# A change to a kernel

A Trainium2 kernel in raw Bass. Each change is traced through the code before it is run; then its result is given, and at the end why.

## The inputs

The reference program's inputs, by name, type and shape:

~~~text
x: float32 [32, 128, 128]
ctx_768: float32 [32, 77, 96]
g_xattn: float32 [1]
g_ffn: float32 [1]
L0_xattn_norm_g: float32 [128]
L0_xattn_norm_b: float32 [128]
L0_xattn_tnorm_g: float32 [96]
L0_xattn_tnorm_b: float32 [96]
L0_xattn_Wq: float32 [128, 128]
L0_xattn_bq: float32 [128]
L0_xattn_Wk: float32 [96, 128]
L0_xattn_bk: float32 [128]
L0_xattn_Wv: float32 [96, 128]
L0_xattn_bv: float32 [128]
L0_ffn_w_router: float32 [128, 8]
L0_ffn_w1: float32 [8, 128, 128]
L0_ffn_w2: float32 [8, 128, 128]
~~~

## The kernel

This version passes the check below. Parts that the changes do not touch are left out, as marked.

~~~python
from contextlib import ExitStack
import concourse.bass as bass
from concourse import mybir
ALU = mybir.AluOpType
ACT = mybir.ActivationFunctionType
AX = mybir.AxisListType
F32 = mybir.dt.float32
F32R = mybir.dt.float32r
BF16 = mybir.dt.bfloat16
F16 = mybir.dt.float16
U32 = mybir.dt.uint32
G = 4
PARTS = 3
TERMS = PARTS * PARTS
HEADS_S1 = [(0, 6), (6, 12), (12, 16)]
CH = 4
SLOTS = 4
EPS = 1e-5
def landed(s, par, dmas=1):
    return dmas * (8 * (s - par) + 16)
def at(steps, n, name):
    return len(steps) * n + steps.index(name) + 1
AB_USES = [
    (-1, "turn2"), (0, "s1c2"), (-1, "route2"), (1, "k"), (0, "mT2"), (1, "q"), (0, "s1a3"), (0, "s1b3"),
    (-1, "turn3"), (0, "s1c3"), (-1, "route3"), (1, "v"), (0, "mT3"), (-1, "gates"), (1, "s1a0"), (1, "s1b0"),
    (0, "turn0"), (1, "s1c0"), (0, "route0"), (1, "mT0"), (1, "s1a1"), (1, "s1b1"),
    (0, "turn1"), (1, "s1c1"), (0, "route1"), (1, "mT1"), (2, "ctxT"), (1, "s1a2"), (1, "s1b2"), (2, "xT"),
]
AB_SHIFT = {name: -shift for shift, name in AB_USES}
AB_HALF = len(AB_USES) // 2
def ab_order(step, tiles):
    return [name for shift, name in AB_USES if 0 <= step + shift < tiles]
STATS = ["ctx_stats", "x_stats", "ctx_moments", "x_moments"]
NORM = ["ctx_normed", "x_normed"]
NORM_P = ["cvar_eps", "crstd", "var_eps", "rstd"]
SPLIT = ["rest", "mid", "lo"]
MAXP = ["hi", "rest", "mid", "lo"]
POST = ["summed", "recip", "scaled", "x1", "stats", "moments", "normed"]
LATE = ["top", "x_lo"]
POST_P = ["var_eps", "rstd"]
GATE = ["diff", "index", "den", "idx_f", "eq1", "eq2", "second", "both", "gates"]
def flamingo_kernel(nc, x, ctx, g_xattn, g_ffn, norm_g, norm_b, tnorm_g, tnorm_b,
                    Wq, bq, Wk, bk, Wv, bv, w_router, w1, w2, out):
    B, T, D = x.shape
    N, L = ctx.shape[1:]
    E = w_router.shape[1]
    H = 16
    HD = D // H
    S = B // G
    GT = G * T
    QR = TERMS * HD
    Q_DMAS = 2 * PARTS - 1
    MR = QR + PARTS
    NC = H // CH
    VC = HD * PARTS + 1
    SCALE = float(HD) ** -0.5
    GATE_CUTS = (0, 2, 5, E)
    assert T == 128 and D == 128 and S % 2 == 0 and S >= 6 and E == 8
# ... lines 59 to 61 left out
    gates_dram = nc.dram_tensor("gates_scratch", [2, E, G, T], F32, kind="Internal").ap()
    with ExitStack() as stack:
        def sb(name, shape, dt=F32):
            return stack.enter_context(nc.sbuf_tensor(name, shape, dt))
        def sem(name):
            return stack.enter_context(nc.semaphore(name))
        def sems(name, n):
            return [sem(f"{name}{i}") for i in range(n)]
        ident = sb("ident", [128, 128])
# ... lines 71 to 83 left out
        w1_lo = sb("w1_lo", [D, E, D], F32R)
        w2s = sb("w2s", [D, E, D])
        vec = sb("vec", [128, 10])
        CONSTS, ONES, WEIGHTS = 11, 3, 4
        HW_WEIGHTS, POOL_WEIGHTS = 9, 3
        NG, NB_, BQ, BK, TG, TB, GX, GF, BQS = range(9)
        def col(i, n=128):
            return vec[0:n, i:i + 1]
        x_sb = sb("x_sb", [T, 2, G, D])
# ... lines 93 to 102 left out
        cnT = sb("cnT", [L + 1, G * N])
        q32 = sb("q32", [D, GT])
        k32 = sb("k32", [D, G * N])
        v32 = sb("v32", [N, G, D])
        q_rest = sb("q_rest", [D, GT])
        k_rest = sb("k_rest", [D, G * N])
        v_rest = sb("v_rest", [N, G, D])
        q_parts = sb("q_parts", [D, PARTS, GT], BF16)
        k_parts = sb("k_parts", [D, PARTS, G * N], BF16)
        qs = sb("qs", [MR, 2, H, GT], BF16)
        ks = sb("ks", [MR, 2, H, G * N], BF16)
        vs = sb("vs", [N, 2, G, H, VC], BF16)
        negm = sb("negm", [T, H])
        m_rest = sb("m_rest", [T, H])
        m_parts = sb("m_parts", [T, PARTS, H], BF16)
        mT = sb("mT", [PARTS * H, 2, T], BF16)
        LR = NC
        p32 = sb("p32", [N, LR, CH * T])
        p_hi = sb("p_hi", [N, LR, CH * T], F16)
        p_lo = sb("p_lo", [N, LR, CH * T], F16)
        o = sb("o", [T, D])
        rden = sb("rden", [T, H])
        x1 = sb("x1", [T, 2, G, D])
# ... lines 126 to 139 left out
        gates = sb("gates", [T, E, G])
# ... lines 141 to 145 left out
        def ps(name):
            return stack.enter_context(nc.psum_tensor(name, [128, 512], F32))
# ... lines 148 to 150 left out
        bank_c = ps("c")
        bank_ab = [ps("ab_0"), ps("ab_1")]
# ... lines 153 to 156 left out
        x_in, ctx_in, res_in = sems("x_in", 2), sems("ctx_in", 2), sems("res_in", 2)
        ab_ready, ab_taken = sems("ab_ready", 2), sems("ab_taken", 2)
        stats_d, norm_d, norm_p = sem("stats_d"), sem("norm_d"), sem("norm_p")
        split_q, split_k, split_v = sem("split_q"), sem("split_k"), sem("split_v")
        q_stacked, k_stacked = sems("q_stacked", 2), sems("k_stacked", 2)
        ones_made, ones_in = sem("ones_made"), sem("ones_in")
        max_d = sem("max_d")
        m_in = sems("m_in", G)
        s2_ready = sem("s2_ready")
        hi_done, p_done, lo_done = sem("hi_done"), sem("p_done"), sem("lo_done")
        pv_done = sem("pv_done")
        post_d, post_p, late_d = sem("post_d"), sem("post_p"), sem("late_d")
        gate_d, gate_e, gate_p = sem("gate_d"), sem("gate_e"), sem("gate_p")
        g_stored = sems("g_stored", 2)
        g_in = [sems(f"g_in{par}_", len(GATE_CUTS) - 1) for par in range(2)]
        xT_done, hi_k, hi_q, hi_v = sem("xT_done"), sem("hi_k"), sem("hi_q"), sem("hi_v")
        h_ready, u_done, hs_done, y_done = sem("h_ready"), sem("u_done"), sem("hs_done"), sem("y_done")
        y_added = sem("y_added")
        stored = sems("stored", 2)
        held_apart = sem("held_apart")
        block = stack.enter_context(nc.Block())
        def apart(eng):
            eng.sem_inc(held_apart, 1)
        def ab(s, name):
            step = s + AB_SHIFT[name]
            if isinstance(s, int):
                before = sum(len(ab_order(t, S)) for t in range(-2, step))
                k = before + ab_order(step, S).index(name)
                return k % 2, k // 2 + 1
            k = sum(len(ab_order(t, S)) for t in (-2, -1, 0)) - len(AB_USES) + ab_order(1, S).index(name)
            return k % 2, AB_HALF * step + k // 2 + 1
# ... lines 188 to 200 left out
        def slots(i, par, loop=False):
# ... lines 202 to 211 left out
        def exists(t, loop=False):
            return loop or 0 <= t < S
# ... lines 214 to 279 left out
            def step(i, par, loop=False):
                for j, near, nxt, third, ffn in slots(i, par, loop):
                    if j == 0 and nxt:
                        stack_k(i + 1, 1 - par, 0, loop)
                    if near[2]:
                        max_rows(*near[2])
                    if j == 0 and nxt:
                        stack_k(i + 1, 1 - par, 1, loop)
                        stack_k(i + 1, 1 - par, 2, loop)
                        for a in range(PARTS):
                            stack_q(i + 1, 1 - par, a, loop)
                        repeat_q(i + 1, 1 - par)
                        load_rows(i + 1, 1 - par, loop)
                    if j == 0 and third and (loop or i > -2):
                        load(i + 2, par, loop)
                    if j == 1 and exists(i - 2, loop):
                        store(i - 2, par)
                    if j == 1 and exists(i - 1, loop):
                        spread_gates(i - 1, 1 - par)
                    if j >= 1 and exists(i - 1, loop):
                        broadcast_gates(i - 1, 1 - par, j - 1)
# ... lines 301 to 304 left out
        def _(pe):
            def claim(s, name, loop=False):
                bank, n = ab(s, name)
                if loop or n > 1:
                    pe.wait_ge(ab_taken[bank], n - 1)
                return bank_ab[bank], ab_ready[bank]
# ... lines 311 to 350 left out
            def max_turn(s, par, j, loop=False):
                pe.wait_ge(max_d, at(MAXP, G * s + j, "lo"))
                p, ready = claim(s, f"mT{j}", loop)
                apart(pe)
                nc.tensor.transpose(p[:, :].bitcast(BF16)[0:PARTS * H, 0:T],
                                    m_parts[:, :, :].rearrange("t a h -> t (a h)"), ident_bf[:, :]).then_inc(ready, 1)
            def scoresT(s, par, j, c, loop=False):
                if not loop and (s, j, c) == (0, 0, 0):
                    pe.wait_ge(ones_in, 16 * 2)
                if c == 0:
                    pe.wait_ge(m_in[j], 16 * s + 16)
                m = NC * (G * s + j) + c
                if loop or m >= 2:
                    pe.wait_ge(p_done, m - 1)
                p = bank_s2[c % 2]
                for h in range(CH * c, CH * c + CH):
                    mm = nc.tensor.matmul(p[0:N, T * (h - CH * c):T * (h - CH * c + 1)],
                                          ks[:, par, h, N * j:N * j + N], qs[:, par, h, T * j:T * j + T],
                                          start=True, stop=True)
                mm.then_inc(s2_ready, 1)
            def values(s, par, j, c, loop=False):
                n = G * s + j
                m = NC * n + c
                if c == 0:
                    pe.wait_ge(split_v, at(SPLIT, s, "lo"))
                    if loop or n > 0:
                        pe.wait_ge(post_d, at(POST, n - 1, "recip"))
                pe.wait_ge(lo_done, m + 1)
                for h in range(CH * c, CH * c + CH):
                    k = T * (h - CH * c)
                    for part in (p_hi, p_lo):
                        mm = nc.tensor.matmul(bank_c[:, VC * h:VC * h + VC], part[:, c, k:k + T],
                                              vs[:, par, j, h, :], start=(h == 0 and part is p_hi),
                                              stop=(part is p_lo), skip_group_check=True)
                mm.then_inc(pv_done, 1)
            def turn(s, par, j, loop=False):
                pe.wait_ge(post_d, at(POST, G * s + j, "normed"))
                p, ready = claim(s, f"turn{j}", loop)
                nc.tensor.transpose(p[:, 0:T], xn2[:, :], ident[:, :]).then_inc(ready, 1)
            def route(s, par, j, loop=False):
                if not loop and (s, j) == (0, 0):
                    pe.wait_ge(experts_in, 16 * 3)
                pe.wait_ge(xT_done, G * s + j + 1)
                p, ready = claim(s, f"route{j}", loop)
                nc.tensor.matmul(p[:, 0:E], xT32[:, j % 2, :], wr[:, :], start=True, stop=True).then_inc(ready, 1)
            def gates_turn(s, loop=False):
                pe.wait_ge(gate_d, at(GATE, s, "gates"))
                p, ready = claim(s, "gates", loop)
                nc.tensor.transpose(p[0:G * E, 0:T], gates[:, :, :].rearrange("t e b -> t (e b)"),
                                    ident[:, :]).then_inc(ready, 1)
            def hidden(s, par, e, loop=False):
                if not loop and (s, e) == (0, 0):
# ... lines 403 to 423 left out
            def step(i, par, loop=False):
                for j, near, nxt, third, ffn in slots(i, par, loop):
                    sf, pf, pending, e = ffn
                    if near[-2]:
                        turn(*near[-2], loop)
                    if pending is not None:
                        output(sf, pf, pending, loop)
                    if near[2]:
                        scores(*near[2], 2, loop)
                    if near[-1]:
                        values(*near[-1], 3, loop)
                    if near[-2]:
                        route(*near[-2], loop)
                    if near[0]:
                        scoresT(*near[0], 1, loop)
                    if e[0] is not None:
                        hidden(sf, pf, e[0], loop)
                    if j == 0 and nxt:
                        project_keys(nxt[0], loop)
                    if e[1] is not None:
                        hidden(sf, pf, e[1], loop)
                    if near[0]:
                        scoresT(*near[0], 2, loop)
                    if j == 1 and nxt:
                        project_values(nxt[0], loop)
                    if near[2]:
                        max_turn(*near[2], loop)
                    if near[0]:
                        values(*near[0], 0, loop)
                    if j == 0 and nxt:
                        project_queries(nxt[0], loop)
                    if e[2] is not None:
                        hidden(sf, pf, e[2], loop)
                    if near[0]:
                        scoresT(*near[0], 3, loop)
                    if e[0] is not None:
                        output(sf, pf, e[0], loop)
                    if j == 1 and exists(i - 1, loop):
                        gates_turn(i - 1, loop)
                    if j == 3 and third:
                        transpose_ctx(third[0], loop)
                    if near[3]:
                        scores(*near[3], 0, loop)
                    if near[1]:
                        scoresT(*near[1], 0, loop)
                    if e[1] is not None:
                        output(sf, pf, e[1], loop)
                    if near[3]:
                        scores(*near[3], 1, loop)
                    if near[0]:
                        values(*near[0], 1, loop)
                    if j == 3 and third:
                        transpose_x(third[0], loop)
                    if near[0]:
                        values(*near[0], 2, loop)
            steps(pe, step)
        @block.scalar
        def _(act):
# ... lines 482 to 504 left out
            def evacuate_k(s, par, loop=False):
# ... lines 506 to 511 left out
                nc.scalar.activation(k32[:, :], bank_ab[bank][:, 0:G * N], ACT.Identity,
                                     bias=col(BK)).then_inc(ab_taken[bank], 1)
            def evacuate_q(s, par, loop=False):
                bank, n = ab(s, "q")
                act.wait_ge(ab_ready[bank], n)
                if loop or s > 0:
                    act.wait_ge(q_stacked[1 - par], landed(s - 1, 1 - par, Q_DMAS))
                nc.scalar.activation(q_parts[:, 0, :], bank_ab[bank][:, :], ACT.Identity,
                                     bias=col(BQS)).then_inc(hi_q, 1)
                nc.scalar.activation(q32[:, :], bank_ab[bank][:, :], ACT.Identity,
                                     bias=col(BQS)).then_inc(ab_taken[bank], 1)
            def evacuate_v(s, par, loop=False):
                bank, n = ab(s, "v")
                if loop or s >= 2:
                    act.wait_ge(pv_done, NC * G * (s - 1))
                act.wait_ge(ab_ready[bank], n)
                nc.scalar.activation(vs[:, par, :, :, 0:HD * PARTS].rearrange("n b h (d a) -> n a (b h) d", a=PARTS)[:, 0],
                                     bank_ab[bank][0:N, :].rearrange("n (c d) -> n c d", d=HD), ACT.Copy,
                                     scale=col(GX, N)).then_inc(hi_v, 1)
                if loop or s > 0:
                    act.wait_ge(split_v, at(SPLIT, s - 1, "rest"))
                nc.scalar.activation(v32[:, :, :].rearrange("n b d -> n (b d)"), bank_ab[bank][0:N, :], ACT.Copy,
                                     scale=col(GX, N)).then_inc(ab_taken[bank], 1)
            def evacuate_turned(s, par, j, loop=False):
                bank, n = ab(s, f"turn{j}")
                act.wait_ge(ab_ready[bank], n)
                nc.scalar.activation(xT32[:, j % 2, :], bank_ab[bank][:, 0:T], ACT.Copy).then_inc(xT_done, 1)
                nc.scalar.activation(x_hi[:, par, T * j:T * j + T], bank_ab[bank][:, 0:T],
                                     ACT.Copy).then_inc(ab_taken[bank], 1)
            def exponent(s, par, j, c, loop=False):
                m = NC * (G * s + j) + c
                act.wait_ge(s2_ready, m + 1)
                if loop or m >= LR:
                    act.wait_ge(pv_done, m - LR + 1)
                src = bank_s2[c % 2][0:N, :]
                nc.scalar.activation(p_hi[:, c, :], src, ACT.Exp).then_inc(hi_done, 1)
                nc.scalar.activation(p32[:, c, :], src, ACT.Exp).then_inc(p_done, 1)
            def square(s, e, loop=False):
                n = E * s + e
                act.wait_ge(u_done, n + 1)
                if loop or n >= 2:
                    act.wait_ge(y_done, n - 1)
                nc.scalar.activation(hs[:, e % 2, :], u[:, e % 2, :], ACT.Square).then_inc(hs_done, 1)
            def gate_exp(s):
                act.wait_ge(gate_d, at(GATE, s, "diff"))
                nc.scalar.activation(gt[:, 1, :], gt[:, 0, :], ACT.Exp).then_inc(gate_e, 1)
                nc.scalar.activation(gt[:, 2, :], gt[:, 0, :], ACT.Exp, scale=0.5).then_inc(gate_e, 1)
            for dst, src in ((col(NG), norm_g.rearrange("(n o) -> n o", o=1)),
                             (col(NB_), norm_b.rearrange("(n o) -> n o", o=1))):
                with nc.allow_non_contiguous_dma(reason="short vectors"):
                    act.dma_start(dst, src).then_inc(w_in, 16)
            act.wait_ge(w_in, 16 * HW_WEIGHTS)
            act.wait_ge(w_in_pool, 16 * POOL_WEIGHTS)
            nc.scalar.activation(vec[:, GX:GX + 2], vec[:, GX:GX + 2], ACT.Tanh).then_inc(tanh_done, 1)
            act.wait_ge(tanh_done, 1)
            act.wait_ge(w_made, WEIGHTS)
            def step(i, par, loop=False):
                for j, near, nxt, third, ffn in slots(i, par, loop):
                    sf, pf, pending, e = ffn
                    if near[0]:
                        exponent(*near[0], 1, loop)
                    if j == 1 and exists(i - 1, loop):
                        gate_exp(i - 1)
                    if j == 0 and nxt:
                        evacuate_k(*nxt, loop)
                    if j == 1 and nxt:
                        evacuate_v(*nxt, loop)
                    if e[0] is not None:
                        square(sf, e[0], loop)
                    if near[2]:
                        max_store(*near[2], loop)
                    if near[0]:
                        exponent(*near[0], 2, loop)
                    if e[1] is not None:
                        square(sf, e[1], loop)
                    if j == 0 and nxt:
                        evacuate_q(*nxt, loop)
                    if j == 3 and third:
                        evacuate_ctxT(third[0])
                    if near[0]:
                        exponent(*near[0], 3, loop)
                    if e[2] is not None:
                        square(sf, e[2], loop)
                    if j == 1 and exists(i - 1, loop):
                        gate_rows(i - 1)
                    if j == 3 and third:
                        evacuate_xT(third[0])
                    if near[-1]:
                        evacuate_turned(*near[-1], loop)
                    if near[1]:
                        exponent(*near[1], 0, loop)
            steps(act, step)
        @block.vector
        def _(dve):
            def stats(s, par, loop=False):
                dve.wait_ge(ctx_in[par], landed(s, par))
                for b in range(G):
                    ins = nc.vector.bn_stats(c_st[:, b, :], ctx_sb[:, par, b, :])
                ins.then_inc(stats_d, 1)
                yield
                dve.wait_ge(x_in[par], landed(s, par))
                for b in range(G):
                    ins = nc.vector.bn_stats(x_st[:, b, :], x_sb[:, par, b, :])
                ins.then_inc(stats_d, 1)
                yield
                dve.wait_ge(stats_d, at(STATS, s, "x_stats"))
                apart(dve)
                for b in range(G):
                    ins = nc.vector.bn_aggr(c_mv[:, b, :], c_st[:, b, :])
                ins.then_inc(stats_d, 1)
                for b in range(G):
                    ins = nc.vector.bn_aggr(x_mv[:, b, :], x_st[:, b, :])
                ins.then_inc(stats_d, 1)
                yield
# ... lines 626 to 643 left out
            def split(s, name, done, src, rest, parts):
                nc.vector.tensor_tensor(rest, src, parts[0], ALU.subtract).then_inc(done, 1)
                yield
                dve.wait_ge(done, at(SPLIT, s, "rest"))
                nc.vector.tensor_copy(parts[1], rest).then_inc(done, 1)
                yield
                dve.wait_ge(done, at(SPLIT, s, "mid"))
                nc.vector.tensor_tensor(parts[2], rest, parts[1], ALU.subtract).then_inc(done, 1)
                yield
            def split_keys(s, par, loop=False):
                bank, n = ab(s, "k")
                dve.wait_ge(ab_taken[bank], n)
                yield from split(s, "k", split_k, k32[:, :], k_rest[:, :], [k_parts[:, a, :] for a in range(PARTS)])
            def split_queries(s, par, loop=False):
                bank, n = ab(s, "q")
                dve.wait_ge(ab_taken[bank], n)
                yield from split(s, "q", split_q, q32[:, :], q_rest[:, :], [q_parts[:, a, :] for a in range(PARTS)])
            def split_values(s, par, loop=False):
                view = vs[:, par, :, :, 0:HD * PARTS].rearrange("n b h (d a) -> n a (b h) d", a=PARTS)
                v = v32[:, :, :].rearrange("n b (h d) -> n (b h) d", d=HD)
                rest = v_rest[:, :, :].rearrange("n b (h d) -> n (b h) d", d=HD)
                bank, n = ab(s, "v")
                dve.wait_ge(ab_taken[bank], n)
                yield from split(s, "v", split_v, v, rest, [view[:, a] for a in range(PARTS)])
            def maximum(s, par, j, loop=False):
                n = G * s + j
                for c, (h0, h1) in enumerate(HEADS_S1):
                    bank, k = ab(s, f"s1{'abc'[c]}{j}")
                    dve.wait_ge(ab_ready[bank], k)
                    nc.vector.tensor_reduce(negm[:, h0:h1],
                                            bank_ab[bank][:, 0:N * (h1 - h0)].rearrange("t (h n) -> t h n", n=N),
                                            AX.X, ALU.max, negate=True).then_inc(ab_taken[bank], 1)
                    yield
                for bank, k in {b: k for b, k in (ab(s, f"s1{u}{j}") for u in "abc")}.items():
                    dve.wait_ge(ab_taken[bank], k)
                nc.vector.tensor_copy(m_parts[:, 0, :], negm[:, :]).then_inc(max_d, 1)
                yield
                dve.wait_ge(max_d, at(MAXP, n, "hi"))
                nc.vector.tensor_tensor(m_rest[:, :], negm[:, :], m_parts[:, 0, :], ALU.subtract).then_inc(max_d, 1)
                yield
                dve.wait_ge(max_d, at(MAXP, n, "rest"))
                nc.vector.tensor_copy(m_parts[:, 1, :], m_rest[:, :]).then_inc(max_d, 1)
                yield
                dve.wait_ge(max_d, at(MAXP, n, "mid"))
                nc.vector.tensor_tensor(m_parts[:, 2, :], m_rest[:, :], m_parts[:, 1, :],
                                        ALU.subtract).then_inc(max_d, 1)
                yield
            def attended(s, par, j, loop=False):
                n = G * s + j
                dve.wait_ge(pv_done, NC * n + NC)
                view = bank_c[:, 0:VC * H].rearrange("t (h v) -> t h v", v=VC)
                nc.vector.tensor_reduce(o[:, :].rearrange("t (h d) -> t h d", d=HD),
                                        view[:, :, 0:HD * PARTS].rearrange("t h (d a) -> t h d a", a=PARTS),
                                        AX.X, ALU.add).then_inc(post_d, 1)
                nc.vector.reciprocal(rden[:, :].rearrange("t (h o) -> t h o", o=1),
                                     view[:, :, HD * PARTS:VC]).then_inc(post_d, 1)
                yield
                dve.wait_ge(post_d, at(POST, n, "recip"))
                nc.vector.tensor_tensor(o[:, :].rearrange("t (h d) -> t h d", d=HD),
                                        o[:, :].rearrange("t (h d) -> t h d", d=HD),
                                        rden[:, :].rearrange("t (h o) -> t h o", o=1).broadcast_to([T, H, HD]),
                                        ALU.mult).then_inc(post_d, 1)
                yield
                if j == 0:
                    dve.wait_ge(res_in[par], landed(s, par))
                    if loop or s >= 2:
                        dve.wait_ge(y_added, s - 1)
                dve.wait_ge(post_d, at(POST, n, "scaled"))
                nc.vector.tensor_tensor(x1[:, par, j, :], x_res[:, par, j, :], o[:, :], ALU.add).then_inc(post_d, 1)
                yield
                dve.wait_ge(post_d, at(POST, n, "x1"))
                nc.vector.bn_stats(st2[:, :], x1[:, par, j, :]).then_inc(post_d, 1)
                yield
                dve.wait_ge(post_d, at(POST, n, "stats"))
                apart(dve)
                nc.vector.bn_aggr(mv2[:, :], st2[:, :]).then_inc(post_d, 1)
                yield
            def normalise2(s, par, j):
                n = G * s + j
                dve.wait_ge(post_p, at(POST_P, n, "rstd"))
                nc.vector.tensor_scalar(xn2[:, :], x1[:, par, j, :], mv2[:, 0:1], rs2[:, 1:2], ALU.subtract,
                                        ALU.mult).then_inc(post_d, 1)
            def low_x(s, par, j):
                bank, k = ab(s, f"turn{j}")
# ... lines 728 to 774 left out
            def gated(s, par, e, loop=False):
# ... lines 776 to 781 left out
                nc.vector.scalar_tensor_tensor(out=u[:, e % 2, :], in0=bank_h[e % 2][:, :], scalar=0.0,
                                               in1=gb[:, par, e, :], op0=ALU.max, op1=ALU.mult).then_inc(u_done, 1)
            def finish(s, par, loop=False):
                dve.wait_ge(y_done, E * s + E)
                dve.wait_ge(stored[par], landed(s, par))
                nc.vector.tensor_tensor(y_out[:, par].rearrange("t b d -> t (b d)"),
                                        x1[:, par].rearrange("t b d -> t (b d)"), bank_y[:, :],
                                        ALU.add).then_inc(y_added, 1)
            def chained(*stages):
                for stage in stages:
                    yield from stage
            def take(stage, count=1):
                for _ in range(count):
                    next(stage, None)
            nc.vector.memset(ones[:, :], 1.0).then_inc(ones_made, 1)
            nc.vector.memset(cnT[L:L + 1, :], 1.0).then_inc(ones_made, 1)
            nc.vector.memset(vs[:, :, :, :, HD * PARTS:VC], 1.0).then_inc(ones_made, 1)
            take(stats(0, 0), 3)
            dve.wait_ge(w_in, 16 * HW_WEIGHTS)
            nc.vector.tensor_copy(wk[:, :].rearrange("c (d h) -> c d h", d=HD),
                                  wk_in[:, :].rearrange("c (h d) -> c d h", d=HD)).then_inc(w_made, 1)
            nc.vector.tensor_scalar(wq[:, :].rearrange("c (d h) -> c d h", d=HD),
                                    wq_in[:, :].rearrange("c (h d) -> c d h", d=HD), SCALE, None,
                                    ALU.mult).then_inc(w_made, 1)
            dve.wait_ge(w_in_pool, 16 * POOL_WEIGHTS)
            nc.vector.tensor_scalar(col(BQS), col(BQ), SCALE, None, ALU.mult).then_inc(w_made, 1)
            dve.wait_ge(const_made, CONSTS)
            nc.vector.tensor_copy(ident_bf[:, :], ident[:, :]).then_inc(w_made, 1)
            def prepare_experts():
                dve.wait_ge(experts_in, 16 * 3)
# ... lines 812 to 816 left out
                nc.vector.tensor_tensor(w1_lo[:, :, :], w1_in[:, :, :], w1_hi[:, :, :].bitcast(F32),
                                        ALU.subtract).then_inc(experts_made, 1)
            def step(i, par, loop=False):
                for j, near, nxt, third, ffn in slots(i, par, loop):
                    sf, pf, pending, e = ffn
                    none = iter(())
                    top_scores = maximum(*near[2], loop) if near[2] else none
                    post = attended(*near[-1], loop) if near[-1] else none
                    gates_now = j == 1 and exists(i - 1, loop)
                    gating = gate(i - 1) if gates_now else none
                    prepare = none
                    if j == 0 and nxt:
                        prepare = chained(split_keys(*nxt, loop), split_queries(*nxt, loop))
                    if j == 1 and nxt:
                        prepare = split_values(*nxt, loop)
                    if j == 2 and third and (loop or i > -2):
                        prepare = stats(*third, loop)
                    if j == 3 and third:
                        prepare = chained(normalise_ctx(*third, loop), normalise_x(*third, loop))
                    if j == 3 and not loop and i == -1:
                        prepare_experts()
                    take(top_scores)
                    take(top_scores)
                    take(top_scores)
                    if j == 1 and exists(i - 2, loop):
                        finish(sf, pf, loop)
                    take(post)
                    take(top_scores)
                    if near[-2]:
                        routed(*near[-2])
                    take(top_scores)
                    take(post)
                    if near[-2]:
                        low_x(*near[-2])
                    take(gating)
                    take(gating)
                    take(top_scores)
                    if e[0] is not None:
                        gated(sf, pf, e[0], loop)
                    take(gating)
                    take(post)
                    take(top_scores)
                    take(post)
                    take(gating)
                    take(gating)
                    take(prepare)
                    take(post)
                    take(prepare)
                    if e[1] is not None:
                        gated(sf, pf, e[1], loop)
                    if e[2] is not None:
                        gated(sf, pf, e[2], loop)
                    take(prepare)
                    take(prepare)
                    take(gating)
                    take(gating)
                    take(prepare)
                    take(gating)
                    take(prepare)
                    if near[-1]:
                        normalise2(*near[-1])
                    take(prepare, 9)
            steps(dve, step)
        @block.gpsimd
        def _(pool):
            def norm_rstd(s, which):
                pool.wait_ge(stats_d, at(STATS, s, f"{which}_moments"))
                apart(pool)
                n, mv, k, scale, eps, names = {"ctx": (N, c_mv, 0, 1.0, EPS, ("cvar_eps", "crstd")),
                                               "x": (T, x_mv, 2, 1.0 + EPS, EPS * EPS, ("var_eps", "rstd"))}[which]
                nc.gpsimd.tensor_scalar(nrm[0:n, k, :], mv[:, :, 1], scale, eps, ALU.mult, ALU.add).then_inc(norm_p, 1)
                pool.wait_ge(norm_p, at(NORM_P, s, names[0]))
                nc.gpsimd.tensor_tensor(nrm[0:n, k + 1, :], nrm[0:n, k, :], neg_half[0:n, :],
                                        ALU.pow).then_inc(norm_p, 1)
            def low_part(s, par, j, c):
                m = NC * (G * s + j) + c
                pool.wait_ge(hi_done, m + 1)
                pool.wait_ge(p_done, m + 1)
                nc.gpsimd.tensor_tensor(p_lo[:, c, :], p32[:, c, :], p_hi[:, c, :],
                                        ALU.subtract).then_inc(lo_done, 1)
            def rstd(s, par, j):
                n = G * s + j
                pool.wait_ge(post_d, at(POST, n, "moments"))
                apart(pool)
                nc.gpsimd.tensor_scalar(rs2[:, 0:1], mv2[:, 1:2], EPS, None, ALU.add).then_inc(post_p, 1)
                pool.wait_ge(post_p, at(POST_P, n, "var_eps"))
                nc.gpsimd.tensor_tensor(rs2[:, 1:2], rs2[:, 0:1], neg_half[:, 0:1], ALU.pow).then_inc(post_p, 1)
            def gate_roots(s):
                pool.wait_ge(gate_d, at(GATE, s, "den"))
                nc.gpsimd.tensor_tensor(gt[:, 4, :], gt[:, 3, :], neg_half[:, :], ALU.pow).then_inc(gate_p, 1)
            def load_experts():
                for dst, src in ((w1_in[:, :, :], w1.rearrange("e c d -> c e d")),
                                 (w2_in[:, :, :], w2.rearrange("e d c -> d e c")), (wr[:, :], w_router)):
                    pool.dma_start(dst, src).then_inc(experts_in, 16)
            nc.gpsimd.memset(ident[:, :], 0.0).then_inc(const_made, 1)
            pool.wait_ge(const_made, 1)
            nc.gpsimd.affine_select(out=ident[:, :], in_=ident[:, :], compare_op=ALU.not_equal, fill=1.0, base=0,
                                    pattern=[[-1, 128]], channel_multiplier=1).then_inc(const_made, 1)
            nc.gpsimd.memset(neg_half[:, :], -0.5).then_inc(const_made, 1)
            for e in range(E):
                nc.gpsimd.memset(iota[:, :, e], float(e)).then_inc(const_made, 1)
            for dst, src in ((col(BQ), bq.rearrange("(h d o) -> d h o", d=HD, o=1)),
                             (col(GX), g_xattn.rearrange("(n o) -> n o", o=1).broadcast_to([128, 1])),
                             (col(GF), g_ffn.rearrange("(n o) -> n o", o=1).broadcast_to([128, 1]))):
                with nc.allow_non_contiguous_dma(reason="short vectors"):
                    pool.dma_start(dst, src).then_inc(w_in_pool, 16)
            for par in range(2):
                nc.gpsimd.memset(y_out[:, par, :, :], 0.0).then_inc(stored[par], 16)
            def step(i, par, loop=False):
                for j, near, nxt, third, ffn in slots(i, par, loop):
                    if not loop and (i, j) == (-1, 0):
                        load_experts()
                    if j == 3 and third:
                        norm_rstd(third[0], "ctx")
                    if near[0]:
                        low_part(*near[0], 0)
                    if j == 3 and third:
                        norm_rstd(third[0], "x")
                    if j == 1 and exists(i - 1, loop):
                        gate_roots(i - 1)
                    if near[0]:
                        low_part(*near[0], 1)
                    if near[-1]:
                        rstd(*near[-1])
                    if near[0]:
                        low_part(*near[0], 2)
                    if near[0]:
                        low_part(*near[0], 3)
            steps(pool, step)
_INS = ["x", "ctx_768", "g_xattn", "g_ffn", "L0_xattn_norm_g", "L0_xattn_norm_b", "L0_xattn_tnorm_g",
        "L0_xattn_tnorm_b", "L0_xattn_Wq", "L0_xattn_bq", "L0_xattn_Wk", "L0_xattn_bk", "L0_xattn_Wv",
        "L0_xattn_bv", "L0_ffn_w_router", "L0_ffn_w1", "L0_ffn_w2"]
def kernel(**inputs):
# ... lines 950 to 955 left out
    for name in _INS:
        a = _np.ascontiguousarray(inputs[name])
        arrays[f"in_{name}_dram"] = a
        args.append(nc.dram_tensor(f"in_{name}_dram", a.shape, _mybir.dt.from_np(a.dtype), kind="ExternalInput").ap())
    args.append(nc.dram_tensor("out_0_dram", tuple(inputs["x"].shape), _mybir.dt.float32, kind="ExternalOutput").ap())
# ... lines 961 to 964 left out
~~~

## The check

Each version is built for the chip and then run in the instruction-level simulator with its race detector on. The run must end, and the outputs must be finite and agree with the reference within bounds. A version can fail by a data race, a semaphore race, a deadlock, NaN or inf, wrong values, a read of memory that it has not written, or a refusal by the build. The simulator fills memory that was never written with NaN and refuses most reads of bytes that still belong to an earlier tile.

## Change 1, to the kernel above

~~~diff
--- before.py
+++ after.py
@@ -21,10 +21,10 @@
 def at(steps, n, name):
     return len(steps) * n + steps.index(name) + 1
 AB_USES = [
-    (-1, "turn2"), (0, "s1c2"), (-1, "route2"), (1, "k"), (0, "mT2"), (1, "q"), (0, "s1a3"), (0, "s1b3"),
-    (-1, "turn3"), (0, "s1c3"), (-1, "route3"), (1, "v"), (0, "mT3"), (-1, "gates"), (1, "s1a0"), (1, "s1b0"),
-    (0, "turn0"), (1, "s1c0"), (0, "route0"), (1, "mT0"), (1, "s1a1"), (1, "s1b1"),
-    (0, "turn1"), (1, "s1c1"), (0, "route1"), (1, "mT1"), (2, "ctxT"), (1, "s1a2"), (1, "s1b2"), (2, "xT"),
+    (-1, "turn2"), (0, "s1c2"), (-1, "route2"), (-1, "o3"), (1, "k"), (0, "mT2"), (1, "q"), (0, "s1a3"), (0, "s1b3"),
+    (-1, "turn3"), (0, "s1c3"), (-1, "route3"), (0, "o0"), (1, "v"), (0, "mT3"), (-1, "gates"), (1, "s1a0"), (1, "s1b0"),
+    (0, "turn0"), (1, "s1c0"), (0, "route0"), (0, "o1"), (1, "mT0"), (1, "s1a1"), (1, "s1b1"),
+    (0, "turn1"), (1, "s1c1"), (0, "route1"), (0, "o2"), (1, "mT1"), (2, "ctxT"), (1, "s1a2"), (1, "s1b2"), (2, "xT"),
 ]
 AB_SHIFT = {name: -shift for shift, name in AB_USES}
 AB_HALF = len(AB_USES) // 2
@@ -35,7 +35,7 @@
 NORM_P = ["cvar_eps", "crstd", "var_eps", "rstd"]
 SPLIT = ["rest", "mid", "lo"]
 MAXP = ["hi", "rest", "mid", "lo"]
-POST = ["summed", "recip", "scaled", "x1", "stats", "moments", "normed"]
+POST = ["recip", "x1", "stats", "moments", "normed"]
 LATE = ["top", "x_lo"]
 POST_P = ["var_eps", "rstd"]
 GATE = ["diff", "index", "den", "idx_f", "eq1", "eq2", "second", "both", "gates"]
@@ -52,7 +52,9 @@
     Q_DMAS = 2 * PARTS - 1
     MR = QR + PARTS
     NC = H // CH
-    VC = HD * PARTS + 1
+    VC = 2 * HD
+    VT = 2 * VC
+    CHUNK_HEADS = [[H // 2 * (c // 2) + 2 * i + c % 2 for i in range(CH)] for c in range(NC)]
     SCALE = float(HD) ** -0.5
     GATE_CUTS = (0, 2, 5, E)
     assert T == 128 and D == 128 and S % 2 == 0 and S >= 6 and E == 8
@@ -103,23 +105,20 @@
         cnT = sb("cnT", [L + 1, G * N])
         q32 = sb("q32", [D, GT])
         k32 = sb("k32", [D, G * N])
-        v32 = sb("v32", [N, G, D])
         q_rest = sb("q_rest", [D, GT])
         k_rest = sb("k_rest", [D, G * N])
-        v_rest = sb("v_rest", [N, G, D])
         q_parts = sb("q_parts", [D, PARTS, GT], BF16)
         k_parts = sb("k_parts", [D, PARTS, G * N], BF16)
         qs = sb("qs", [MR, 2, H, GT], BF16)
         ks = sb("ks", [MR, 2, H, G * N], BF16)
-        vs = sb("vs", [N, 2, G, H, VC], BF16)
+        vs = sb("vs", [N, 2, G, H, VT])
         negm = sb("negm", [T, H])
         m_rest = sb("m_rest", [T, H])
         m_parts = sb("m_parts", [T, PARTS, H], BF16)
         mT = sb("mT", [PARTS * H, 2, T], BF16)
         LR = NC
         p32 = sb("p32", [N, LR, CH * T])
-        p_hi = sb("p_hi", [N, LR, CH * T], F16)
-        p_lo = sb("p_lo", [N, LR, CH * T], F16)
+        oT = sb("oT", [CH * VT, 2 * T])
         o = sb("o", [T, D])
         rden = sb("rden", [T, H])
         x1 = sb("x1", [T, 2, G, D])
@@ -157,19 +156,18 @@
         x_in, ctx_in, res_in = sems("x_in", 2), sems("ctx_in", 2), sems("res_in", 2)
         ab_ready, ab_taken = sems("ab_ready", 2), sems("ab_taken", 2)
         stats_d, norm_d, norm_p = sem("stats_d"), sem("norm_d"), sem("norm_p")
-        split_q, split_k, split_v = sem("split_q"), sem("split_k"), sem("split_v")
+        split_q, split_k = sem("split_q"), sem("split_k")
         q_stacked, k_stacked = sems("q_stacked", 2), sems("k_stacked", 2)
-        ones_made, ones_in = sem("ones_made"), sem("ones_in")
+        ones_made, ones_in, v_ones = sem("ones_made"), sem("ones_in"), sem("v_ones")
         max_d = sem("max_d")
         m_in = sems("m_in", G)
         s2_ready = sem("s2_ready")
-        hi_done, p_done, lo_done = sem("hi_done"), sem("p_done"), sem("lo_done")
-        pv_done = sem("pv_done")
+        p_done, pv_done, o_taken = sem("p_done"), sem("pv_done"), sem("o_taken")
         post_d, post_p, late_d = sem("post_d"), sem("post_p"), sem("late_d")
         gate_d, gate_e, gate_p = sem("gate_d"), sem("gate_e"), sem("gate_p")
         g_stored = sems("g_stored", 2)
         g_in = [sems(f"g_in{par}_", len(GATE_CUTS) - 1) for par in range(2)]
-        xT_done, hi_k, hi_q, hi_v = sem("xT_done"), sem("hi_k"), sem("hi_q"), sem("hi_v")
+        xT_done, hi_k, hi_q, v_done = sem("xT_done"), sem("hi_k"), sem("hi_q"), sem("v_done")
         h_ready, u_done, hs_done, y_done = sem("h_ready"), sem("u_done"), sem("hs_done"), sem("y_done")
         y_added = sem("y_added")
         stored = sems("stored", 2)
@@ -363,8 +361,8 @@
                 if loop or m >= 2:
                     pe.wait_ge(p_done, m - 1)
                 p = bank_s2[c % 2]
-                for h in range(CH * c, CH * c + CH):
-                    mm = nc.tensor.matmul(p[0:N, T * (h - CH * c):T * (h - CH * c + 1)],
+                for i, h in enumerate(CHUNK_HEADS[c]):
+                    mm = nc.tensor.matmul(p[0:N, T * i:T * i + T],
                                           ks[:, par, h, N * j:N * j + N], qs[:, par, h, T * j:T * j + T],
                                           start=True, stop=True)
                 mm.then_inc(s2_ready, 1)
@@ -372,17 +370,26 @@
                 n = G * s + j
                 m = NC * n + c
                 if c == 0:
-                    pe.wait_ge(split_v, at(SPLIT, s, "lo"))
+                    bank, k = ab(s, "v")
+                    pe.wait_ge(v_done, s + 1)
+                    pe.wait_ge(ab_taken[bank], k)
+                    if not loop and n == 0:
+                        pe.wait_ge(v_ones, ONES)
                     if loop or n > 0:
-                        pe.wait_ge(post_d, at(POST, n - 1, "recip"))
-                pe.wait_ge(lo_done, m + 1)
-                for h in range(CH * c, CH * c + CH):
-                    k = T * (h - CH * c)
-                    for part in (p_hi, p_lo):
-                        mm = nc.tensor.matmul(bank_c[:, VC * h:VC * h + VC], part[:, c, k:k + T],
-                                              vs[:, par, j, h, :], start=(h == 0 and part is p_hi),
-                                              stop=(part is p_lo), skip_group_check=True)
+                        pe.wait_ge(o_taken, n)
+                pe.wait_ge(p_done, m + 1)
+                r = T * (c // 2)
+                for i, h in enumerate(CHUNK_HEADS[c]):
+                    mm = nc.tensor.matmul(bank_c[VT * i:VT * i + VT, r:r + T], vs[:, par, j, h, :],
+                                          p32[:, c, T * i:T * i + T], start=(c == 0), stop=(c % 2 == 1),
+                                          skip_group_check=True)
                 mm.then_inc(pv_done, 1)
+            def turn_heads(s, par, j, loop=False):
+                pe.wait_ge(o_taken, G * s + j + 1)
+                p, ready = claim(s, f"o{j}", loop)
+                for r in range(2):
+                    mm = nc.tensor.transpose(p[:, T * r:T * r + T], oT[:, T * r:T * r + T], ident[:, :])
+                mm.then_inc(ready, 1)
             def turn(s, par, j, loop=False):
                 pe.wait_ge(post_d, at(POST, G * s + j, "normed"))
                 p, ready = claim(s, f"turn{j}", loop)
@@ -438,6 +445,8 @@
                         scoresT(*near[0], 1, loop)
                     if e[0] is not None:
                         hidden(sf, pf, e[0], loop)
+                    if near[-1]:
+                        turn_heads(*near[-1], loop)
                     if j == 0 and nxt:
                         project_keys(nxt[0], loop)
                     if e[1] is not None:
@@ -524,14 +533,17 @@
                 bank, n = ab(s, "v")
                 if loop or s >= 2:
                     act.wait_ge(pv_done, NC * G * (s - 1))
+                else:
+                    act.wait_ge(v_ones, ONES)
                 act.wait_ge(ab_ready[bank], n)
-                nc.scalar.activation(vs[:, par, :, :, 0:HD * PARTS].rearrange("n b h (d a) -> n a (b h) d", a=PARTS)[:, 0],
-                                     bank_ab[bank][0:N, :].rearrange("n (c d) -> n c d", d=HD), ACT.Copy,
-                                     scale=col(GX, N)).then_inc(hi_v, 1)
-                if loop or s > 0:
-                    act.wait_ge(split_v, at(SPLIT, s - 1, "rest"))
-                nc.scalar.activation(v32[:, :, :].rearrange("n b d -> n (b d)"), bank_ab[bank][0:N, :], ACT.Copy,
-                                     scale=col(GX, N)).then_inc(ab_taken[bank], 1)
+                for odd, (done, by) in enumerate(((v_done, 1), (ab_taken[bank], 1))):
+                    k = VC * odd
+                    nc.scalar.activation(vs[:, par].rearrange("n b (m o) k -> n o (b m) k", o=2)[:, odd, :, k:k + HD],
+                                         bank_ab[bank][0:N, :].rearrange("n (m o d) -> n o m d", o=2, d=HD)[:, odd],
+                                         ACT.Copy, scale=col(GX, N)).then_inc(done, by)
+            def evacuate_heads(s, par, j):
+                act.wait_ge(pv_done, NC * (G * s + j) + NC)
+                nc.scalar.activation(oT[:, :], bank_c[:, 0:2 * T], ACT.Copy).then_inc(o_taken, 1)
             def evacuate_turned(s, par, j, loop=False):
                 bank, n = ab(s, f"turn{j}")
                 act.wait_ge(ab_ready[bank], n)
@@ -544,7 +556,6 @@
                 if loop or m >= LR:
                     act.wait_ge(pv_done, m - LR + 1)
                 src = bank_s2[c % 2][0:N, :]
-                nc.scalar.activation(p_hi[:, c, :], src, ACT.Exp).then_inc(hi_done, 1)
                 nc.scalar.activation(p32[:, c, :], src, ACT.Exp).then_inc(p_done, 1)
             def square(s, e, loop=False):
                 n = E * s + e
@@ -568,6 +579,8 @@
             def step(i, par, loop=False):
                 for j, near, nxt, third, ffn in slots(i, par, loop):
                     sf, pf, pending, e = ffn
+                    if near[-1]:
+                        evacuate_heads(*near[-1])
                     if near[0]:
                         exponent(*near[0], 1, loop)
                     if j == 1 and exists(i - 1, loop):
@@ -658,13 +671,6 @@
                 bank, n = ab(s, "q")
                 dve.wait_ge(ab_taken[bank], n)
                 yield from split(s, "q", split_q, q32[:, :], q_rest[:, :], [q_parts[:, a, :] for a in range(PARTS)])
-            def split_values(s, par, loop=False):
-                view = vs[:, par, :, :, 0:HD * PARTS].rearrange("n b h (d a) -> n a (b h) d", a=PARTS)
-                v = v32[:, :, :].rearrange("n b (h d) -> n (b h) d", d=HD)
-                rest = v_rest[:, :, :].rearrange("n b (h d) -> n (b h) d", d=HD)
-                bank, n = ab(s, "v")
-                dve.wait_ge(ab_taken[bank], n)
-                yield from split(s, "v", split_v, v, rest, [view[:, a] for a in range(PARTS)])
             def maximum(s, par, j, loop=False):
                 n = G * s + j
                 for c, (h0, h1) in enumerate(HEADS_S1):
@@ -690,25 +696,22 @@
                 yield
             def attended(s, par, j, loop=False):
                 n = G * s + j
-                dve.wait_ge(pv_done, NC * n + NC)
-                view = bank_c[:, 0:VC * H].rearrange("t (h v) -> t h v", v=VC)
-                nc.vector.tensor_reduce(o[:, :].rearrange("t (h d) -> t h d", d=HD),
-                                        view[:, :, 0:HD * PARTS].rearrange("t h (d a) -> t h d a", a=PARTS),
-                                        AX.X, ALU.add).then_inc(post_d, 1)
+                bank, k = ab(s, f"o{j}")
+                view = bank_ab[bank][:, 0:VC * H].rearrange("t (h v) -> t h v", v=VC)
+                dve.wait_ge(ab_ready[bank], k)
                 nc.vector.reciprocal(rden[:, :].rearrange("t (h o) -> t h o", o=1),
-                                     view[:, :, HD * PARTS:VC]).then_inc(post_d, 1)
+                                     view[:, :, HD:HD + 1]).then_inc(post_d, 1)
                 yield
                 dve.wait_ge(post_d, at(POST, n, "recip"))
-                nc.vector.tensor_tensor(o[:, :].rearrange("t (h d) -> t h d", d=HD),
-                                        o[:, :].rearrange("t (h d) -> t h d", d=HD),
+                nc.vector.tensor_tensor(o[:, :].rearrange("t (h d) -> t h d", d=HD), view[:, :, 0:HD],
                                         rden[:, :].rearrange("t (h o) -> t h o", o=1).broadcast_to([T, H, HD]),
-                                        ALU.mult).then_inc(post_d, 1)
+                                        ALU.mult).then_inc(ab_taken[bank], 1)
                 yield
                 if j == 0:
                     dve.wait_ge(res_in[par], landed(s, par))
                     if loop or s >= 2:
                         dve.wait_ge(y_added, s - 1)
-                dve.wait_ge(post_d, at(POST, n, "scaled"))
+                dve.wait_ge(ab_taken[bank], k)
                 nc.vector.tensor_tensor(x1[:, par, j, :], x_res[:, par, j, :], o[:, :], ALU.add).then_inc(post_d, 1)
                 yield
                 dve.wait_ge(post_d, at(POST, n, "x1"))
@@ -795,7 +798,6 @@
                     next(stage, None)
             nc.vector.memset(ones[:, :], 1.0).then_inc(ones_made, 1)
             nc.vector.memset(cnT[L:L + 1, :], 1.0).then_inc(ones_made, 1)
-            nc.vector.memset(vs[:, :, :, :, HD * PARTS:VC], 1.0).then_inc(ones_made, 1)
             take(stats(0, 0), 3)
             dve.wait_ge(w_in, 16 * HW_WEIGHTS)
             nc.vector.tensor_copy(wk[:, :].rearrange("c (d h) -> c d h", d=HD),
@@ -827,8 +829,6 @@
                     prepare = none
                     if j == 0 and nxt:
                         prepare = chained(split_keys(*nxt, loop), split_queries(*nxt, loop))
-                    if j == 1 and nxt:
-                        prepare = split_values(*nxt, loop)
                     if j == 2 and third and (loop or i > -2):
                         prepare = stats(*third, loop)
                     if j == 3 and third:
@@ -840,11 +840,11 @@
                     take(top_scores)
                     if j == 1 and exists(i - 2, loop):
                         finish(sf, pf, loop)
-                    take(post)
                     take(top_scores)
                     if near[-2]:
                         routed(*near[-2])
                     take(top_scores)
+                    take(post)
                     take(post)
                     if near[-2]:
                         low_x(*near[-2])
@@ -888,12 +888,6 @@
                 pool.wait_ge(norm_p, at(NORM_P, s, names[0]))
                 nc.gpsimd.tensor_tensor(nrm[0:n, k + 1, :], nrm[0:n, k, :], neg_half[0:n, :],
                                         ALU.pow).then_inc(norm_p, 1)
-            def low_part(s, par, j, c):
-                m = NC * (G * s + j) + c
-                pool.wait_ge(hi_done, m + 1)
-                pool.wait_ge(p_done, m + 1)
-                nc.gpsimd.tensor_tensor(p_lo[:, c, :], p32[:, c, :], p_hi[:, c, :],
-                                        ALU.subtract).then_inc(lo_done, 1)
             def rstd(s, par, j):
                 n = G * s + j
                 pool.wait_ge(post_d, at(POST, n, "moments"))
@@ -920,6 +914,12 @@
                              (col(GF), g_ffn.rearrange("(n o) -> n o", o=1).broadcast_to([128, 1]))):
                 with nc.allow_non_contiguous_dma(reason="short vectors"):
                     pool.dma_start(dst, src).then_inc(w_in_pool, 16)
+            nc.gpsimd.memset(vs[:, :, :, :, :], 0.0).then_inc(v_ones, 1)
+            pool.wait_ge(v_ones, 1)
+            for odd in range(2):
+                k = VC * odd + HD
+                nc.gpsimd.memset(vs[:, :, :, :, :].rearrange("n p b (m o) k -> n o (p b m) k", o=2)[:, odd, :, k:k + 1],
+                                 1.0).then_inc(v_ones, 1)
             for par in range(2):
                 nc.gpsimd.memset(y_out[:, par, :, :], 0.0).then_inc(stored[par], 16)
             def step(i, par, loop=False):
@@ -928,20 +928,12 @@
                         load_experts()
                     if j == 3 and third:
                         norm_rstd(third[0], "ctx")
-                    if near[0]:
-                        low_part(*near[0], 0)
                     if j == 3 and third:
                         norm_rstd(third[0], "x")
                     if j == 1 and exists(i - 1, loop):
                         gate_roots(i - 1)
-                    if near[0]:
-                        low_part(*near[0], 1)
                     if near[-1]:
                         rstd(*near[-1])
-                    if near[0]:
-                        low_part(*near[0], 2)
-                    if near[0]:
-                        low_part(*near[0], 3)
             steps(pool, step)
 _INS = ["x", "ctx_768", "g_xattn", "g_ffn", "L0_xattn_norm_g", "L0_xattn_norm_b", "L0_xattn_tnorm_g",
         "L0_xattn_tnorm_b", "L0_xattn_Wq", "L0_xattn_bq", "L0_xattn_Wk", "L0_xattn_bk", "L0_xattn_Wv",
~~~

### Trace

1. The diff in order.
- `AB_USES` gains o3, o0, o1, o2.
- `POST` shrinks to five names. VC=16, VT=32 and `CHUNK_HEADS` are new.
- SBUF: `v32`, `v_rest`, `p_hi`, `p_lo` go. `vs` becomes fp32 with 32 columns, and `oT` [128, 256] is new.
- Semaphores: `split_v`, `hi_done`, `lo_done`, `hi_v` go. `v_ones`, `o_taken`, `v_done` come.
- PE: `scoresT` reorders heads, `values` writes a transposed `bank_c`, and `turn_heads` is new.
- ACT: `evacuate_v` writes twice into `vs`, `evacuate_heads` is new, and one Exp goes.
- DVE: `split_values` and the `vs` ones memset go, `attended` reads an ab bank, and the takes move.
- Pool: `low_part` goes, and three `vs` memsets come.

2. Ab bookkeeping. The list has 9+9+7+9=34 entries, so `AB_HALF`=17 and bank parity repeats every step. Steps -2, -1 and 0 hold 2, 15 and 28 uses, 45 in all. At loop step 1 the index is 45-34+idx plus 17 pairs, so k=45+idx, equal to the unrolled count. PE issue order at j=0 is turn2, s1c2, route2, o3, k, mT2, q, s1a3, s1b3. At j=1 it is turn3, s1c3, route3, o0, v, mT3, gates, s1a0, s1b0. At j=3 it is turn1, s1c1, route1, o2, mT1, ctxT, s1a2, s1b2, xT. All agree with the list.

3. Do heads land where `attended` reads them? HD=8 and H=16. Chunks are [0,2,4,6], [1,3,5,7], [8,10,12,14], [9,11,13,15]. Head 2i+o of half r lands in rows 32i+16o onward, columns 128r onward. After the transpose its column is 128r+32i+16o = 16·head. The view takes d at 0:8 and the denominator at 8, where `vs` has ones at `VC * odd + HD`. Head 11 gives r=1, i=1, o=1, column 176 = 16·11.

4. Does `start=(c == 0)` lose sums? Each i owns one quadrant. The c=0 matmul clears that quadrant's bits across the bank and writes columns 0:128, and c=1 adds. At c=2, columns 128:256 have clear bits and are overwritten, then c=3 adds. This is the bank × quadrant rule of the Trainium skill's PSUM page. Both halves are fully written before `oT` is filled. The transposes in `turn_heads` accumulate nothing, so the second one's clear leaves the first one's data.

5. Operands. The `values` operands are both fp32, and its output starts at partitions 0, 32, 64, 96 with 32 rows. `turn_heads` has fp32 data and identity and writes fp32 PSUM. ACT and DVE do the PSUM reads, while Pool touches only SBUF. Space per partition: `vs` 6400 to 16384 and `oT` +1024, against 12288 removed, giving -1280 bytes.

6. Is `vs` initialised and ordered? Pool zeroes it, waits for `v_ones` 1, then writes two disjoint sets of ones, reaching 3. ACT waits for 3 at s=0 and s=1, and PE waits for 3 at n=0. For s=2, `pv_done` 16 means set 0's readers are finished. `evacuate_v` writes even heads with `v_done` and odd heads with `ab_taken`, and `values` waits for both. Its (b m) order matches bank columns 128b+16m+8o.

7. Can `bank_c` collide? `evacuate_heads` for n waits for `pv_done` 4n+4. `values(n,0)` waits for `o_taken` n, raised by the evacuation of n-1. For n=5 that is 5. DVE no longer reads this bank.

8. Can the `oT` write for n overrun the transposes of n-1? PE issues `turn_heads(n-1)` after `values(n-1,3)` and before `values(n,0)`. The increment to 4n+4 sits on a later matmul, and the TensorE page states that matmuls complete in program order. That wait covers the earlier `oT` read. The same increments release `p32`: `pv_done` m-3 precedes chunk m's Exp.

9. Does the new round trip form a cycle? In a middle slot ACT starts with `evacuate_heads`, needing `values(near[-1],3)`. PE reaches it after turn, the pending output and the c score group, and its p chunk was made in the previous slot. Then o claims its bank: o3 waits for s1c2, which DVE's third take releases. DVE reaches its two post takes needing o, and PE has no `max_turn` before o. mT2 waits for o3's `ab_taken`, given by the second post take. At j=1 ACT `gate_exp` waits for DVE past those takes, and `turn_heads` precedes `project_values`, so that also runs. `low_x` now stands behind o; an FFN starting at j=1 would matter, but `gates_turn` for that tile comes only at j=1, later than `hidden` e[0]. `ffn_units` and `hidden` are left out, so that part rests on the printed gate order.

10. `attended` has five yields and five takes: two together, then three. `post_d` rises for recip, x1, stats, moments and normed, five as in `POST`. The multiply carries `ab_taken`, and the x1 add waits for that k, so `o` is complete. The reciprocal finishes before the multiply starts, so releasing the bank at the multiply is safe.

11. The removed ones memset. `ones_made` now rises to 2, while `ONES` stays 3. The three printed `v_ones` increments satisfy every printed wait on `ONES`. The printed passing code has no wait on `ones_made`, so its waits are in left-out lines. If one asks for `ONES`, it never passes; if it asks for 1 or 2, it does. The printed lines do not decide this, and it is the main remaining doubt.

12. Ends. At n=0 there is no `o_taken` wait and the bank is unused. The last tile's o3 is claimed in the drain step through shift -1, as turn3 is. All printed waits on removed semaphores went with their blocks.

13. Weighing. No printed line yields a fault. The riskiest new access is the reuse of single-buffered `oT`, closed by `act.wait_ge(pv_done, NC * (G * s + j) + NC)` with PE order. The forecast is a pass, with a deadlock on `ones_made` as the leading alternative.

Verdict before the run: it passes the check (chance of passing: 60 in 100).

### Result

The version passed the check. It also gave the right result on a Trainium2 chip.

## Why change 1 passed

A near version failed with a semaphore race:

~~~text
SemaphoreRace: SP (I-62) waits for semaphore $126 ones_made >= 1, which can be met by DVE (I-4344) (incremented it to 1) and also by Pool (I-6157) (incremented it to 3): on hardware the wait may pass after either.
~~~

From that version to this one:

~~~diff
--- before.py
+++ after.py
@@ -87,5 +87,5 @@
         w2s = sb("w2s", [D, E, D])
         vec = sb("vec", [128, 10])
-        CONSTS, ONES, WEIGHTS = 11, 5, 4
+        CONSTS, ONES, WEIGHTS = 11, 3, 4
         HW_WEIGHTS, POOL_WEIGHTS = 9, 3
         NG, NB_, BQ, BK, TG, TB, GX, GF, BQS = range(9)
@@ -159,5 +159,5 @@
         split_q, split_k = sem("split_q"), sem("split_k")
         q_stacked, k_stacked = sems("q_stacked", 2), sems("k_stacked", 2)
-        ones_made, ones_in = sem("ones_made"), sem("ones_in")
+        ones_made, ones_in, v_ones = sem("ones_made"), sem("ones_in"), sem("v_ones")
         max_d = sem("max_d")
         m_in = sems("m_in", G)
@@ -375,5 +375,5 @@
                     pe.wait_ge(ab_taken[bank], k)
                     if not loop and n == 0:
-                        pe.wait_ge(ones_made, ONES)
+                        pe.wait_ge(v_ones, ONES)
                     if loop or n > 0:
                         pe.wait_ge(o_taken, n)
@@ -535,5 +535,5 @@
                     act.wait_ge(pv_done, NC * G * (s - 1))
                 else:
-                    act.wait_ge(ones_made, ONES)
+                    act.wait_ge(v_ones, ONES)
                 act.wait_ge(ab_ready[bank], n)
                 for odd, (done, by) in enumerate(((v_done, 1), (ab_taken[bank], 1))):
@@ -915,10 +915,10 @@
                 with nc.allow_non_contiguous_dma(reason="short vectors"):
                     pool.dma_start(dst, src).then_inc(w_in_pool, 16)
-            nc.gpsimd.memset(vs[:, :, :, :, :], 0.0).then_inc(ones_made, 1)
-            pool.wait_ge(ones_made, 3)
+            nc.gpsimd.memset(vs[:, :, :, :, :], 0.0).then_inc(v_ones, 1)
+            pool.wait_ge(v_ones, 1)
             for odd in range(2):
                 k = VC * odd + HD
                 nc.gpsimd.memset(vs[:, :, :, :, :].rearrange("n p b (m o) k -> n o (p b m) k", o=2)[:, odd, :, k:k + 1],
-                                 1.0).then_inc(ones_made, 1)
+                                 1.0).then_inc(v_ones, 1)
             for par in range(2):
                 nc.gpsimd.memset(y_out[:, par, :, :], 0.0).then_inc(stored[par], 16)
~~~

The easiest place to break was the handover of the new Pool memsets of `vs`. The version gives them their own semaphore. Pool raises `v_ones` to 1 with the zero fill, waits with `pool.wait_ge(v_ones, 1)`, and its two memsets of ones raise it to 3. ACT (s=0 and s=1) and PE (n=0) wait for `ONES` = 3, which needs all three. `ones_made` keeps only the two DVE memsets, on `ones` and `cnT`.

In the near version Pool raised `ones_made` too. The message names SP's wait `ones_made >= 1`, met by DVE (I-4344) or by Pool (I-6157). Nothing holds back Pool's zero fill, likely I-6157, so it could come first and let SP pass before DVE's memset had finished. The near `pool.wait_ge(ones_made, 3)` holds back only what Pool issues after it, not the zero fill. SP's lines are left out; that it then reads DVE's ones is likely.

The deciding rule comes from the message: a wait must not be meetable by one engine's increment and also by another's when nothing orders the two. In the kernel before the change, the printed increments of `ones_made` all came from DVE. The version passed the check and was right on the chip; the near version on a chip: not run.

The trace in hindsight. Step 6 comes nearest to the deciding point: it shows Pool raising `v_ones` to 3 and ACT and PE waiting for 3. It never says why that counter is kept apart from `ones_made`, which is what the near run shows; step 13 names `oT` as the riskiest access instead. The recounts agree: 34 uses, 2+15+28=45, column 176, -1280 bytes, five takes. Step 11 rested on left-out waits and left open whether one asks `ones_made` for 3; the result settles that none blocks, and the message prints SP's wait as `>= 1`. Step 9 rested partly on the left-out `ffn_units` and `hidden`; the pass settles that no cycle forms there.

To carry over. When initialising memsets move to another engine, check that their increments do not go to a semaphore which the old engine still raises and on which a third engine waits for a low value, unless they are ordered after that wait or after the increments it counts; list every increment that could meet each wait.
